# A change to a kernel

A Trainium2 kernel in Tile. Each change is traced through the code before it is run; then its result is given, and at the end why.

## The inputs

From the reference program:

~~~python
kernel_name = 'mk_flamingo_gated_d1_seqx_r8_ee8ec2'
~~~

The reference program's inputs, by name, type and shape:

~~~text
x: float32 [32, 128, 128]
ctx_1024: float32 [32, 128, 128]
g_xattn: float32 [1]
g_ffn: float32 [1]
L0_xattn_Wqkv: float32 [128, 384]
L0_xattn_bqkv: float32 [384]
L0_xattn_Wqkv_aux: float32 [128, 384]
L0_xattn_bqkv_aux: float32 [384]
L0_xattn_Wo: float32 [128, 128]
L0_xattn_bo: float32 [128]
L0_xattn_g: float32 [16]
L0_ffn_gate_w: float32 [64, 128]
L0_ffn_gate_bias: float32 [64]
L0_ffn_We_gate: float32 [64, 128, 64]
L0_ffn_We_up: float32 [64, 128, 64]
L0_ffn_We_down: float32 [64, 64, 128]
L0_ffn_Ws_gate: float32 [128, 64]
L0_ffn_Ws_up: float32 [128, 64]
L0_ffn_Ws_down: float32 [64, 128]
~~~

## The kernel

This version passes the check below. Parts that the changes do not touch are left out, as marked.

~~~python
# ... lines 1 to 13 stand in the diff
PSUM = bass.MemoryType.PSUM
BEHIND = mybir.DependencyInfo(mybir.DependencyClass.NoSync, mybir.DependencyReason.DATA)
AFTER = mybir.DependencyInfo(mybir.DependencyClass.Sync, mybir.DependencyReason.DATA)
P = 128
H = 16
DH = 8
SLOT = 32
MX = 2 * DH
BG = 4
AG = 2
# ... lines 24 to 37 stand in the diff
    tc: tile.TileContext,
    x: bass.AP,
    ctx_1024: bass.AP,
    g_xattn: bass.AP,
    g_ffn: bass.AP,
    Wqkv: bass.AP,
    bqkv: bass.AP,
    Wqkv_aux: bass.AP,
    bqkv_aux: bass.AP,
    Wo: bass.AP,
    bo: bass.AP,
    g_head: bass.AP,
    gate_w: bass.AP,
    gate_bias: bass.AP,
    We_gate: bass.AP,
    We_up: bass.AP,
    We_down: bass.AP,
    Ws_gate: bass.AP,
    Ws_up: bass.AP,
    Ws_down: bass.AP,
    out: bass.AP,
):
    nc = tc.nc
    B, S, D = x.shape
    NBLK = B // BG
    TB = BG * S
    const = ctx.enter_context(tc.tile_pool(name="const", bufs=1))
    keep = ctx.enter_context(tc.tile_pool(name="keep", bufs=1))
    dram = ctx.enter_context(tc.tile_pool(name="dram", bufs=1, space=bass.MemoryType.DRAM))
    ictx = ExitStack()
    lp = ctx.enter_context(tc.tile_pool(name="lp", bufs=2))
    fix = ctx.enter_context(tc.tile_pool(name="fix", bufs=1))
    work = ctx.enter_context(tc.tile_pool(name="work", bufs=2))
    ps_s = ctx.enter_context(tc.tile_pool(name="ps_s", bufs=3, space=PSUM))
    early = ExitStack()
    ps_m = [early.enter_context(tc.tile_pool(name="ps_m", bufs=2, space=PSUM))]
    ps_y = []
    def bank(name):
        return ps_m[-1].tile([P, 512], F32, tag="m", name=name)
    def banks(name):
        return ps_s.tile([P, 2, 512], F32, tag="s", name=name)
    def share_banks():
        early.close()
        ps_m.append(ctx.enter_context(tc.tile_pool(name="ps_m1", bufs=1, space=PSUM)))
        ps_y.append(ctx.enter_context(tc.tile_pool(name="ps_y", bufs=1, space=PSUM)))
    x_sb = [keep.tile([P, BG, D], F32, name=f"x{bg}") for bg in range(NBLK)]
    ctx_sb_of = {}
    def load_x(a):
        bg, h = divmod(a, BG // AG)
        nc.sync.dma_start(
            out=x_sb[bg][:, ts(h, AG), :],
            in_=x[a * AG : (a + 1) * AG].rearrange("b t d -> t b d"),
        )
    def load_context(a):
        if a * AG < B:
            ctx_sb_of[a] = keep.tile([P, AG, D], F32, tag="ctx", name=f"ctx{a}", bufs=2)
            nc.sync.dma_start(
                out=ctx_sb_of[a], in_=ctx_1024[a * AG : (a + 1) * AG].rearrange("b t d -> t b d")
            )
    init = ictx.enter_context(tc.tile_pool(name="init", bufs=1))
    def load_rows(src, n, name, pool=const):
        t = pool.tile([P, n], F32, name=name)
        nc.sync.dma_start(out=t, in_=src.partition_broadcast(P))
        return t
# ... lines 102 to 109 stand in the diff
        rows = bias[off : off + D].rearrange("(g r e) -> r g e", r=2, e=MX)
# ... lines 111 to 116 stand in the diff
    make_identity(nc, ident)
    warm = banks("warm")
    for n in range(WARM):
        nc.tensor.matmul(warm[:, n % 2, 0:P], ident, ident, start=True, stop=True)
    wpad = const.tile([P, 3, 2, 4, SLOT], F32, name="wpad")
    nc.gpsimd.memset(wpad, 0.0)
    mhalf = const.tile([P, BG], F32, name="mhalf")
    nc.gpsimd.memset(mhalf, -0.5)
    blk = init.tile([P, H, DH], F32, name="blk")
    nc.gpsimd.memset(blk, 1.0)
    for base, step, mult in ((0, -DH, 1), (DH - 1, DH, -1)):
        cleared = nc.gpsimd.affine_select(
            out=blk,
            in_=blk,
            compare_op=ALU.is_ge,
            fill=0.0,
            base=base,
# ... lines 134 to 140 stand in the diff
    nc.vector.tensor_reduce(
        mask, blk[:, :, 0].rearrange("p (g j) -> p j g", j=4), AX.X, ALU.add
    )
    nc.scalar.activation(init.tile([1, 1], F32, name="table"), one, AF.Tanh)
    V = nc.vector
    newest = {}
    def follow(inst, engine):
        if engine in newest:
            tc.add_manual_dep(inst.ins, newest[engine], BEHIND)
        return inst
    def ln_stats(src, mv):
        st = work.tile([P, V.BN_STATS_DIM], F32, tag="bnst", name="bnst", bufs=4)
        V.bn_stats(st, src)
        V.bn_aggr(mv, st)
    def ln_scales(mv, n, name):
        rs = work.tile([P, n], F32, tag=f"rs{n}", name=f"rs_{name}")
        nc.gpsimd.tensor_scalar(rs, mv[:, :, 1], EPS, None, ALU.add)
        k = nc.gpsimd.tensor_tensor(rs, rs, mhalf[:, 0:n], ALU.pow)
        newest["POOL"] = k.ins.name
        return rs
    def normalize(engine, dst, src, mv, rs, i):
        return engine.tensor_scalar(
            dst, src, mv[:, i, 0:1], rs[:, i : i + 1], ALU.subtract, ALU.mult
        )
    for n, (w, off) in enumerate(((wqkv_sb, 0), (wqkv_sb, D), (wqkva_sb, D))):
# ... lines 166 to 174 left out
    def clear_values(n):
        k = follow(nc.gpsimd.memset(vpads[n], 0.0), "POOL")
        tc.add_manual_dep(k.ins, cleared.ins.name, BEHIND)
# ... lines 178 to 181 left out
    def copy_some():
        for qk, bd in copies:
            for r in range(2):
                for j in range(2):
                    if j == 0 and ps_y:
                        nc.scalar.mul(bd[:, r, j, :], qk[:, r], mask[:, j : j + 1])
                    else:
                        nc.gpsimd.tensor_scalar(
                            bd[:, r, j, :], qk[:, r], mask[:, j : j + 1], None, ALU.mult
                        )
        copies.clear()
    parts = {}
    def prepare(a):
        bg, h = divmod(a, BG // AG)
        xs = x_sb[bg][:, ts(h, AG), :]
        ctx_sb = ctx_sb_of.pop(a)
        mv = work.tile([P, AG, 2], F32, tag="mv", name=f"mv{a}")
        for i in range(AG):
            ln_stats(xs[:, i, :], mv[:, i, :])
        rs = ln_scales(mv, AG, f"a{a}")
        yield
        xn = lp.tile([P, AG, D], F32, tag="xn", name=f"xn{a}")
# ... lines 204 to 210 stand in the diff
                nc.tensor.transpose(tp[:, ts((1 - n) * AG + i, P)], src[:, i, :], ident)
        nc.scalar.copy(srcT.rearrange("p k s -> p (k s)"), tp)
        load_context(a + 1)
        if a + 2 < 2 * NBLK:
            load_x(a + 2)
        yield
        qkk = [lp.tile([P, 2, AG * S], F32, tag=f"qk{n}", name=f"qk{a}_{n}") for n in range(3)]
        bds = [lp.tile([P, 2, 2, AG * S], F32, tag=f"bd{n}", name=f"bd{a}_{n}") for n in range(3)]
        vs = vpads[a % 2]
        for n, kind in ((1, 0), (0, 0), (2, 1)):
            pp = bank(f"pp{a}_{n}").rearrange("p (r s) -> p r s", r=2)
            for r in range(2):
                nc.tensor.matmul(
                    pp[:, r],
                    wpad[:, n, r].rearrange("p g e -> p (g e)"),
                    srcT[:, kind],
# ... lines 227 to 229 left out
            if a == 0 and n == 1:
                for k in range(WARM // 2):
                    nc.tensor.matmul(warm[:, k % 2, 0:P], ident, ident, start=True, stop=True)
# ... lines 233 to 240 left out
            else:
                for r in range(2):
                    k = nc.scalar.activation(
# ... lines 244 to 246 left out
                        scale=mask[:, 0:1],
# ... lines 248 to 263 left out
        for kind in range(2):
# ... lines 265 to 289 left out
    gw_sb = init.tile([E, D], F32, name="gw_sb")
# ... lines 291 to 294 left out
    bps = banks("bps")
    for n in range(3):
        for r in range(2):
            nc.tensor.matmul(
                bps[:, 0, n * 2 + r : n * 2 + r + 1],
                bpad[:, n, r].rearrange("p g e -> p (g e)"),
                one,
                start=True,
                stop=True,
            )
    V.tensor_copy(bcol.rearrange("p n r -> p (n r)"), bps[:, 0, 0:6])
    for j in range(2):
        V.tensor_scalar(bcolj[:, j], bcol, mask[:, j : j + 1], None, ALU.mult)
    next(steps)
    clear_values(0)
    next(steps)
# ... lines 311 to 316 stand in the diff
    follow(nc.scalar.activation(tgf, gf, AF.Tanh), "ACT")
    follow(
        V.tensor_scalar(gcoef[:, 1, :], gcoef[:, 1, :], HALF, HALF, ALU.mult, ALU.add), "DVE"
    )
    V.tensor_scalar(gcoef[:, 0, :], gcoef[:, 1, :], -1.0, 1.0, ALU.mult, ALU.add)
    for kind, w in enumerate((wqkv_sb, wqkva_sb)):
        V.tensor_tensor(
            wv_sb[:, kind].rearrange("p (h e) -> p h e", e=DH),
            w[:, 2 * D : 3 * D].rearrange("p (h e) -> p h e", e=DH),
            gcoef[:, kind, :].unsqueeze(2).to_broadcast([P, H, DH]),
            ALU.mult,
        )
# ... lines 329 to 334 stand in the diff
                nc.gpsimd.tensor_tensor(
                    cv[:, kind, r].rearrange("p g (j e) -> p g j e", e=DH),
                    bias.rearrange("p (g r j e) -> p r g j e", r=2, j=2, e=DH)[:, r],
                    gcoef[:, kind, :]
                    .rearrange("p (g r j) -> p r g j", r=2, j=2)[:, r]
                    .unsqueeze(3)
                    .to_broadcast([P, 4, 2, DH]),
                    ALU.mult,
                )
        cvs = init.tile([P, D], F32, name="cvs")
        nc.gpsimd.tensor_tensor(
# ... lines 346 to 348 left out
            ALU.add,
        )
        cps = bank("cps")
        nc.tensor.transpose(cps[:, 0:D], cvs, ident)
        nc.tensor.transpose(cps[:, D : D + E], gw_sb, ident[:E, :E])
        cvT = init.tile([P, D], F32, name="cvT")
        V.tensor_copy(cvT, cps[:, 0:D])
        V.tensor_copy(gwT, cps[:, D : D + E])
        bops = bank("bops")
# ... lines 358 to 363 stand in the diff
    wd_sb = keep.tile([P, NPAIR, D], F32, name="wd_sb")
    wsg_sb = keep.tile([P, F], F32, name="wsg_sb")
    wsu_sb = keep.tile([P, F], F32, name="wsu_sb")
    wsd_sb = keep.tile([F, D], F32, name="wsd_sb")
    def load_experts(e0):
        e1, p0 = e0 + 8, e0 // 2
        yield nc.sync.dma_start(
            out=wg_sb[:, e0:e1, :], in_=We_gate[e0:e1].rearrange("e d f -> d e f")
        )
        yield nc.sync.dma_start(
            out=wu_sb[:, e0:e1, :], in_=We_up[e0:e1].rearrange("e d f -> d e f")
        )
        yield nc.sync.dma_start(
            out=wd_sb[:, p0 : p0 + 4, :],
            in_=We_down[e0:e1].rearrange("(p e) f d -> (e f) p d", e=2),
        )
    def load_shared():
        yield nc.sync.dma_start(out=wsg_sb, in_=Ws_gate)
        yield nc.sync.dma_start(out=wsu_sb, in_=Ws_up)
# ... lines 383 to 389 stand in the diff
        qkk, vs, bds = parts[a]
        return b, kind, i, qkk[0], qkk[1 + kind], vs[:, kind], bds[0], bds[1 + kind]
    nm_of = {}
# ... lines 393 to 399 stand in the diff
                p0 = g * SLOT
                mm = nc.tensor.matmul(
                    sp[g // 2][:, g % 2, 2 * r : 2 * r + 2, :],
                    q[p0 : p0 + SLOT, r, ts(i, S)],
                    kbd[p0 : p0 + SLOT, r, :, ts(i, S)],
                    start=True,
                    stop=True,
                )
        reached[u] = mm.ins.name
        for gp in range(2):
            V.tensor_reduce(
                nm[:, :, 2 * gp : 2 * gp + 2, MX].rearrange("p b g -> p g b"),
                sp[gp],
                AX.X,
# ... lines 414 to 416 left out
        nm_of[u] = nm
    qa_of = {}
    def queries(u):
        b, kind, i, q, k, v, qbd, kbd = unit_parts(u)
        nm = nm_of.pop(u)
# ... lines 422 to 433 left out
    def softmax(u):
        b, kind, i, q, k, v, qbd, kbd = unit_parts(u)
        qa = qa_of.pop(u)
        st = [banks(f"st{u}_{gp}").rearrange("p g (n s) -> p g n s", s=S) for gp in range(2)]
        for r in range(2):
            for g in range(4):
                p0 = g * SLOT
                nc.tensor.matmul(
                    st[g // 2][:, g % 2, 2 * r : 2 * r + 2, :],
                    k[p0 : p0 + SLOT, r, ts(i, S)],
                    qa[p0 : p0 + SLOT, r],
# ... lines 445 to 448 left out
        for gp in range(2):
            pt = work.tile([P, 2, 4, S], F32, tag="pt", name=f"pt{u}_{gp}", bufs=3)
            nc.scalar.activation(pt, st[gp], AF.Exp, scale=1.0 / math.sqrt(DH))
            p_of[u].append(pt)
    osb_of = {}
    def values(u):
        b, kind, i, q, k, v, qbd, kbd = unit_parts(u)
        pt = p_of.pop(u)
        op = bank(f"op{u}").rearrange("p (n s) -> p n s", s=S)
        for r in range(2):
            for j in range(2):
                for g in range(4):
                    nc.tensor.matmul(
                        op[g * SLOT : (g + 1) * SLOT, r],
                        v[:, i, g, 2 * r + j, :],
                        pt[g // 2][:, g % 2, 2 * r + j, :],
                        start=j == 0,
# ... lines 466 to 472 stand in the diff
        ot = bank(f"ot{b}")
        for n in range(4):
            nc.tensor.transpose(ot[:, ts(n, S)], osb[:, n, :], ident)
# ... lines 476 to 482 stand in the diff
            rd.unsqueeze(3).to_broadcast([P, H, 2, DH]),
            ALU.mult,
        )
        return at.rearrange("p n j e -> p (n j e)")
    def mix(b, af):
        mt = bank(f"mt{b}")
        for kind in range(2):
            nc.tensor.matmul(
                mt[:, 0:S], af[:, ts(kind, D)], ident, start=kind == 0, stop=kind == 1
            )
        msb = work.tile([P, S], F32, tag="msb", name=f"msb{b}")
        nc.scalar.copy(msb, mt[:, 0:S])
        return msb
    def project(b, msb):
        bg, i = divmod(b, BG)
        yp = bank(f"yp{b}")
        nc.tensor.matmul(yp[:, 0:D], msb, wo_sb, start=True, stop=True)
# ... lines 500 to 510 stand in the diff
            if i == 1:
                yield False
        yield True
# ... lines 514 to 520 stand in the diff
        lg = bank(f"lg{t}")
        for i in range(BG):
            nc.tensor.matmul(lg[:, ts(i, E)], xt[:, ts(i, P)], gwT, start=True, stop=True)
        s = new([BG, E], "sc")
# ... lines 525 to 533 stand in the diff
        yield False
        v = sb.rearrange("p t (g m) -> p (t g) m", g=NG)
        G = BG * NG
        hi, lo = new([G, 4], "hi4"), new([G, 4], "lo4")
        V.tensor_tensor(hi, v[:, :, 0:4], v[:, :, 4:8], ALU.max)
        V.tensor_tensor(lo, v[:, :, 0:4], v[:, :, 4:8], ALU.min)
        for m in (2, 1):
            h2, l2, mn = new([G, m], f"hi{m}"), new([G, m], f"lo{m}"), new([G, m], f"mn{m}")
# ... lines 542 to 546 left out
            if m == 2:
                yield False
        gs = new([BG, NG], "gs")
        V.tensor_tensor(gs.rearrange("p t g -> p (t g)"), hi[:, :, 0], lo[:, :, 0], ALU.add)
        yield False
        other = gs.unsqueeze(2).to_broadcast([P, BG, NG, NG])
        own = gs.unsqueeze(3).to_broadcast([P, BG, NG, NG])
        gt, eq = new([BG, NG, NG], "gt"), new([BG, NG, NG], "eq")
        V.tensor_tensor(gt, other, own, ALU.is_gt)
        V.tensor_tensor(eq, other, own, ALU.is_equal)
        yield False
        V.tensor_tensor(eq, eq, lower.unsqueeze(1).to_broadcast([P, BG, NG, NG]), ALU.mult)
        V.tensor_tensor(gt, gt, eq, ALU.add)
        yield False
        gm = new([G], "gm")
        V.tensor_reduce(gm, gt.rearrange("p t i j -> p (t i) j"), AX.X, ALU.add)
        V.tensor_scalar(gm, gm, float(TG), None, ALU.is_lt)
        pen = new([G], "pen")
        V.tensor_scalar(pen, gm, BIG, -BIG, ALU.mult, ALU.add)
        yield False
        V.tensor_tensor(v, v, gm.unsqueeze(2).to_broadcast([P, G, E // NG]), ALU.mult)
        V.tensor_tensor(v, v, pen.unsqueeze(2).to_broadcast([P, G, E // NG]), ALU.add)
        yield False
        sel = new([BG, E], "sel")
        for i in range(BG):
            top = rt.tile([P, TOPK], F32, tag="top", name=f"top{t}_{i}", bufs=4)
            V.max(top, sb[:, i, :])
            V.match_replace(sel[:, i, :], top, sb[:, i, :], -3.3e38)
# ... lines 575 to 581 stand in the diff
        V.tensor_reduce(den, tw, AX.X, ALU.add)
        V.tensor_scalar(den, den, 1e-20, None, ALU.add)
# ... lines 584 to 625 stand in the diff
            sums[t] = ps_y[0].tile([P, TB], F32, tag="y", name=f"y{t}")
        nc.tensor.matmul(
            sums[t],
            wd_sb[:, n, :] if n < NPAIR else wsd_sb,
            h if n < NPAIR else h[0:F],
            start=n == NPAIR,
            stop=n == NPAIR - 1,
        )
        if n == NPAIR - 1:
            ysb = hp.tile([P, TB], F32, tag="th", name=f"ysb{t}", bufs=3)
            w = TB // 2 if t == NBLK - 1 else TB
            for k in range(TB // w):
                nc.scalar.activation(
                    ysb[:, ts(k, w)], sums[t][:, ts(k, w)], AF.Identity, scale=tgf
                )
            ended.append((t, ysb, w // P))
    ended = []
    def finish(t, ysb, w):
        yt = bank(f"yt{t}")
        for k in range(BG // w):
            for i in range(k * w, (k + 1) * w):
                nc.tensor.transpose(yt[:, ts(i, P)], ysb[:, ts(i, P)], ident)
            xs = x_sb[t][:, ts(k, w), :]
            V.tensor_tensor(
                xs.rearrange("p t d -> p (t d)"),
                yt[:, ts(k, w * P)],
                xs.rearrange("p t d -> p (t d)"),
                ALU.add,
            )
# ... lines 655 to 669 stand in the diff
    takes_bank = False
    outputs = iter(())
    def route_some(n, free=False):
        nonlocal routed, takes_bank
        for _ in range(n):
            if not routing or takes_bank and not free:
                return
            free = False
            takes_bank = next(routing[0], None)
            if takes_bank is None:
                routing.pop(0)
                routed += 1
                if routed == 1:
                    share_banks()
    def use_bank():
        if ended:
            finish(*ended.pop(0))
        else:
            route_some(1, True)
    def output(b, osb):
        at = divide(b, osb)
        yield
        msb = mix(b, at)
        yield
        project(b, msb)
        if b % BG == BG - 1:
            routing.append(route(b // BG))
    def more(it):
        next(it, None)
    tc_order = ExitStack()
    tc_order.enter_context(
        tc.manual_schedule(
            engines={
                mybir.EngineType.PE,
                mybir.EngineType.Activation,
                mybir.EngineType.DVE,
                mybir.EngineType.Pool,
# ... lines 707 to 713 stand in the diff
        if u % UA == 0 and 0 < u:
            steps = prepare(u // UA + 1) if u < NU - UA else iter(())
        mixed = bool(ps_y)
        if 0 <= u - 1 < NU:
            queries(u - 1)
        if u == 0:
            first, steps = steps, prepare(1)
            more(steps)
            more(steps)
        if u < NU:
            scores_max(u)
        if u == 0:
            finish_gates()
            more(first)
            ictx.close()
# ... lines 729 to 734 stand in the diff
                in_=lower,
                compare_op=ALU.is_gt,
                fill=0.0,
                base=0,
                pattern=[[1, NG], [-1, NG]],
# ... lines 740 to 747 stand in the diff
            more(steps)
            copy_some()
        osb = values(u - 2) if 0 <= u - 2 < NU else None
        if osb is not None:
            outputs = output((u - 2) // 2, osb)
        if 0 <= u - 1 < NU:
            softmax(u - 1)
        if not mixed:
            more(outputs)
            route_some(1)
            if k == 0 < u:
                more(steps)
            if u:
                more(steps)
            copy_some()
            route_some(2)
            if k % 2 == 0:
                use_bank()
            continue
        add_up()
        if k % 2 == 0:
            more(outputs)
        elif k == 1:
            more(steps)
# ... lines 772 to 778 stand in the diff
        elif k == 2:
            more(steps)
        else:
            use_bank()
# ... lines 783 to 789 stand in the diff
        else:
            more(steps)
# ... lines 792 to 811 stand in the diff
    "x",
    "ctx_1024",
    "g_xattn",
    "g_ffn",
    "L0_xattn_Wqkv",
    "L0_xattn_bqkv",
    "L0_xattn_Wqkv_aux",
# ... lines 819 to 832 left out
def kernel(**inputs):
# ... lines 834 to 840 left out
    for name in _INS:
        a = _np.ascontiguousarray(inputs[name])
        arrays[f"in_{name}_dram"] = a
        args.append(
            nc.dram_tensor(
# ... lines 846 to 848 left out
    for i, (shape, dtype) in enumerate(_OUTS):
        dt = _mybir.dt.from_np(_np.dtype(dtype))
        args.append(nc.dram_tensor(f"out_{i}_dram", shape, dt, kind="ExternalOutput").ap())
# ... lines 852 to 856 left out
~~~

## The check

Each version is built for the chip and then run in the instruction-level simulator with its race detector on. The run must end, and the outputs must be finite and agree with the reference within bounds. A version can fail by a data race, a semaphore race, a deadlock, NaN or inf, wrong values, a read of memory that it has not written, or a refusal by the build. The simulator fills memory that was never written with NaN and refuses most reads of bytes that still belong to an earlier tile. Tile gives a tile its slot at its first write; tiles of one tag take their slots in the order in which the code first writes them, while other ready work may be reordered; a deadlock over slots is found when the kernel is built.

## Change 1, to the kernel above

~~~diff
--- before.py
+++ after.py
@@ -1,13 +1,16 @@
 import math
 from contextlib import ExitStack
 from functools import partial
+from itertools import islice
 import concourse.bass as bass
 import concourse.tile as tile
 from concourse import mybir
-from concourse.bass import ts
+from concourse.bass import IndirectOffsetOnAxis, ds, ts
 from concourse.masks import make_identity
 from concourse._compat import with_exitstack
 F32 = mybir.dt.float32
+I32 = mybir.dt.int32
+U32 = mybir.dt.uint32
 AF = mybir.ActivationFunctionType
 ALU = mybir.AluOpType
 AX = mybir.AxisListType
@@ -24,14 +27,23 @@
 E = 64
 F = 64
 NPAIR = E // 2
-PQ = 2
+PQ = 1
+S0 = 1
+ROUNDS = (3, 3)
+DUE = 46
+MORE = 9
 LAG = 2
 WARM = 16
 NG, TG, TOPK = 8, 4, 8
+EG = E // NG
+GP = EG // 2
+ST = 128
+QS = 4
 ROUTE_SCALE = 2.5
 HALF = 0.5
 BIG = 3.0e38
 EPS = 1e-5
+ROUND = 12582912.0
 @with_exitstack
 def gated_block_kernel(
     ctx: ExitStack,
@@ -102,8 +114,8 @@
     bpad = init.tile([1, 3, 2, 4, SLOT], F32, name="bpad")
     nc.vector.memset(bpad, 0.0)
     nc.vector.memset(bpad[:, 1:3, :, :, MX : MX + 1], 1.0)
-    wqkv_sb = const.tile([P, 3 * D], F32, name="wqkv_sb")
-    wqkva_sb = const.tile([P, 3 * D], F32, name="wqkva_sb")
+    wqkv_sb = init.tile([P, 3 * D], F32, name="wqkv_sb")
+    wqkva_sb = init.tile([P, 3 * D], F32, name="wqkva_sb")
     load_x(0)
     nc.scalar.dma_start(out=wqkv_sb, in_=Wqkv)
     for n, (bias, off) in enumerate(((bqkv, 0), (bqkv, D), (bqkv_aux, D))):
@@ -111,6 +123,21 @@
         nc.sync.dma_start(out=bpad[:, n, :, :, 0:MX], in_=rows.unsqueeze(0))
     nc.scalar.dma_start(out=wqkva_sb, in_=Wqkv_aux)
     load_context(0)
+    NW = D + E
+    NT = [-(-(n * TB * TG // ST + NG - 1) // QS) * QS for n in ROUNDS]
+    NQ = [n // QS for n in NT]
+    xslot = [dram.tile([n * ST, NW], F32, tag=f"xs{c}", name=f"xslot{c}") for c, n in enumerate(NT)]
+    yslot = [dram.tile([n * ST, D], F32, tag=f"ys{c}", name=f"yslot{c}") for c, n in enumerate(NT)]
+    S1 = S0 + sum(ROUNDS)
+    zero = keep.tile([P, NW], F32, name="zero")
+    nc.gpsimd.memset(zero, 0.0)
+    def clear_slots():
+        for c, n in enumerate(NT):
+            rows = xslot[c].rearrange("(a p r) d -> a p r d", p=P, r=8)
+            for a in range(n * ST // P // 8):
+                yield nc.sync.dma_start(
+                    out=rows[a], in_=zero.unsqueeze(1).to_broadcast([P, 8, NW])
+                )
     one = init.tile([1, 1], F32, name="one")
     nc.vector.memset(one, 1.0)
     ident = const.tile([P, P], F32, name="ident")
@@ -134,7 +161,7 @@
             pattern=[[step, H], [0, DH]],
             channel_multiplier=mult,
         )
-    nmpads = [fix.tile([P, 4, 4, SLOT], F32, name=f"nm{n}") for n in range(3)]
+    nmpads = [fix.tile([P, 4, 4, SLOT], F32, name=f"nm{n}") for n in range(2)]
     for t in nmpads:
         nc.vector.memset(t, 0.0)
     mask = const.tile([P, 4], F32, name="mask")
@@ -204,7 +231,7 @@
         for i in range(AG):
             normalize(nc.gpsimd if a else V, xn[:, i, :], xs[:, i, :], mv, rs, i)
         yield
-        srcT = lp.tile([P, 2, AG * S], F32, tag="srcT", name=f"srcT{a}")
+        srcT = lp.tile([P, 2, AG * S], F32, tag="srcT", name=f"srcT{a}", bufs=1)
         tp = bank(f"tp{a}")
         for n, src in enumerate((ctx_sb, xn)):
             for i in range(AG):
@@ -311,6 +338,7 @@
     next(steps)
     tgx = const.tile([P, 1], F32, name="tgx")
     tgf = const.tile([P, 1], F32, name="tgf")
+    tgf2 = const.tile([P, 1], F32, name="tgf2")
     gcoef = init.tile([P, 2, H], F32, name="gcoef")
     follow(nc.scalar.activation(gcoef[:, 1, :], gh, AF.Tanh, scale=HALF), "ACT")
     follow(nc.scalar.activation(tgx, gx, AF.Tanh), "ACT")
@@ -329,6 +357,7 @@
     next(steps)
     def finish_gates():
         V.tensor_scalar(wo_sb, wo_sb, tgx, None, ALU.mult)
+        V.tensor_scalar(tgf2, tgf, 2.0, None, ALU.mult)
         cv = init.tile([P, 2, 2, 4, MX], F32, name="cv")
         for kind, bias in enumerate((bv_bc, bva_bc)):
             for r in range(2):
@@ -358,6 +387,40 @@
         nc.tensor.matmul(bops[:, 0:D], cvT, wo_sb, start=True, stop=True)
         V.scalar_tensor_tensor(tgbo, bo_bc, tgx, bops[:, 0:D], ALU.mult, ALU.add)
     gwT = const.tile([P, E], F32, name="gwT")
+    ones = const.tile([P, P], F32, name="ones")
+    before = const.tile([P, P], F32, name="before")
+    number = const.tile([P, NG], F32, name="number")
+    tcol = const.tile([P, 1], F32, name="tcol")
+    def count_tables():
+        nc.gpsimd.memset(ones, 1.0)
+        nc.gpsimd.affine_select(
+            out=before,
+            in_=ones,
+            compare_op=ALU.is_gt,
+            fill=0.0,
+            base=0,
+            pattern=[[1, P]],
+            channel_multiplier=-1,
+        )
+        nc.gpsimd.iota(
+            number, [[1, NG]], base=0, channel_multiplier=0, allow_small_or_imprecise_dtypes=True
+        )
+        nc.gpsimd.iota(
+            tcol, [[P, 1]], base=0, channel_multiplier=1, allow_small_or_imprecise_dtypes=True
+        )
+        for c in range(len(ROUNDS)):
+            for k in state[c]:
+                nc.gpsimd.memset(state[c][k], 0.0)
+    place, table, state = [], [], []
+    for c, n in enumerate(ROUNDS):
+        place.append(keep.tile([P, n * BG, TG], U32, name=f"place{c}"))
+        table.append(keep.tile([1, P], I32, name=f"table{c}"))
+        state.append(
+            {
+                k: keep.tile([P, w], F32, tag=f"st_{k}{c}", name=f"{k}{c}")
+                for k, w in (("cnt", NG), ("tiles", NG), ("off", NG), ("used", 1), ("owner", NG))
+            }
+        )
     lower = const.tile([P, NG, NG], F32, name="lower")
     wg_sb = keep.tile([P, E, F], F32, name="wg_sb")
     wu_sb = keep.tile([P, E, F], F32, name="wu_sb")
@@ -383,7 +446,10 @@
         yield nc.sync.dma_start(out=wsd_sb, in_=Ws_down)
     weight_loads = [partial(load_experts, e0) for e0 in range(0, E, 8)] + [load_shared]
     mv2 = [keep.tile([P, BG, 2], F32, tag=f"mv2_{i}", name=f"mv2_{i}") for i in range(NBLK)]
-    w_dram = [dram.tile([E, TB], F32, tag=f"wd{t}", name=f"w_dram{t}") for t in range(NBLK)]
+    w_dram = {
+        t: dram.tile([E, TB], F32, tag=f"wd{t}", name=f"w_dram{t}")
+        for t in (*range(S0), *range(S1, NBLK))
+    }
     def unit_parts(u):
         b, kind = divmod(u, 2)
         a, i = divmod(b, AG)
@@ -393,7 +459,7 @@
     reached = {}
     def scores_max(u):
         b, kind, i, q, k, v, qbd, kbd = unit_parts(u)
-        nm = nmpads[u % 3]
+        nm = nmpads[u % 2]
         sp = [banks(f"sp{u}_{gp}").rearrange("p g (n s) -> p g n s", s=S) for gp in range(2)]
         for r in range(2):
             for g in range(4):
@@ -466,7 +532,7 @@
                         stop=j == 1,
                     )
         if kind == 0:
-            osb_of[b] = work.tile([P, 4, S], F32, tag="osb", name=f"osb{b}")
+            osb_of[b] = work.tile([P, 4, S], F32, tag="osb", name=f"osb{b}", bufs=1)
         nc.scalar.copy(osb_of[b][:, 2 * kind : 2 * kind + 2, :], op[:, 0:2])
         return osb_of.pop(b) if kind else None
     def divide(b, osb):
@@ -476,7 +542,7 @@
         oh = ot.rearrange("p (n e) -> p n e", e=SLOT)
         rd = work.tile([P, H, 2], F32, tag="rd", name=f"rd{b}")
         V.reciprocal(rd, oh[:, :, MX : MX + 2])
-        at = work.tile([P, H, 2, DH], F32, tag="at", name=f"at{b}")
+        at = work.tile([P, H, 2, DH], F32, tag="at", name=f"at{b}", bufs=1)
         V.tensor_tensor(
             at,
             oh[:, :, 0:MX].rearrange("p n (j e) -> p n j e", e=DH),
@@ -500,11 +566,19 @@
         V.tensor_tensor(x_sb[bg][:, i, :], yp[:, 0:D], x_sb[bg][:, i, :], ALU.add)
         ln_stats(x_sb[bg][:, i, :], mv2[bg][:, i, :])
     xT = {}
+    scatters = [[] for _ in ROUNDS]
+    to_scatter = []
+    def scatter_some(n):
+        for _ in range(min(n, len(to_scatter))):
+            f, *a = to_scatter.pop(0)
+            f(*a)
     def route(t):
         def new(shape, tag):
             return rt.tile([P, *shape], F32, tag=tag, name=f"{tag}_{t}")
         rs = ln_scales(mv2[t], BG, f"r{t}")
-        xn = new([BG, D], "xn2")
+        sparse = S0 <= t < S1
+        row = rt.tile([P, BG, NW], F32, tag="row", name=f"row{t}", bufs=2)
+        xn = row[:, :, 0:D]
         yield False
         for i in range(BG):
             normalize(nc.gpsimd, xn[:, i, :], x_sb[t][:, i, :], mv2[t], rs, i)
@@ -514,7 +588,7 @@
         tp = bank(f"xtp{t}")
         for i in range(BG):
             nc.tensor.transpose(tp[:, ts(i, P)], xn[:, i, :], ident)
-        xt = rt.tile([P, TB], F32, tag="xT", name=f"xT{t}", bufs=2)
+        xt = rt.tile([P, TB], F32, tag="xTs" if sparse else "xT", name=f"xT{t}")
         xT[t] = xt
         nc.scalar.copy(xt, tp)
         yield True
@@ -525,9 +599,19 @@
         sf = s.rearrange("p t e -> p (t e)")
         nc.scalar.activation(sf, lg[:, 0 : BG * E], AF.Exp, scale=-1.0)
         yield False
+        if sparse:
+            h = hidden(t, NPAIR)
+            yield False
         V.tensor_scalar(sf, sf, 1.0, None, ALU.add)
         V.reciprocal(s[:, 0:2], s[:, 0:2])
-        yield False
+        yield sparse
+        if sparse:
+            y = bank(f"sh{t}")
+            for i in range(BG):
+                nc.tensor.matmul(y[:, ts(i, D)], h[0:F, ts(i, P)], wsd_sb, start=True, stop=True)
+            xs = x_sb[t].rearrange("p t d -> p (t d)")
+            V.scalar_tensor_tensor(xs, y, tgf, xs, ALU.mult, ALU.add)
+            yield False
         V.reciprocal(s[:, 2:4], s[:, 2:4])
         sb = new([BG, E], "sb")
         V.tensor_tensor(sb, s, gb_bc.unsqueeze(1).to_broadcast([P, BG, E]), ALU.add)
@@ -575,7 +659,7 @@
             if i % 2:
                 yield False
         V.tensor_tensor(sel, sel, sb, ALU.not_equal)
-        tw = new([BG, E], "tw")
+        tw = row[:, :, D:NW]
         V.tensor_tensor(tw, sel, s, ALU.mult)
         yield False
         den = new([BG], "den")
@@ -584,42 +668,266 @@
         V.reciprocal(den, den)
         yield False
         V.tensor_tensor(tw, tw, den.unsqueeze(2).to_broadcast([P, BG, E]), ALU.mult)
-        V.tensor_scalar(tw, tw, HALF * ROUTE_SCALE, None, ALU.mult)
+        V.tensor_scalar(tw, tw, ROUTE_SCALE * (HALF if t < S1 else 1.0), None, ALU.mult)
+        if sparse:
+            yield from find_places(t, gm, row, new)
+            return
         yield True
         wp = bank(f"wp{t}")
         for i in range(BG):
             nc.tensor.transpose(wp[0:E, ts(i, P)], tw[:, i, :], ident)
-        wT = rt.tile([E, TB], F32, tag="wT", name=f"wT{t}")
-        nc.scalar.copy(wT, wp[0:E, :])
-        nc.sync.dma_start(out=w_dram[t], in_=wT)
-        load_weights(t, 0)
+        wT = rt.tile([P, TB], F32, tag="wT", name=f"wT{t}")
+        nc.scalar.copy(wT[0:E], wp[0:E, :])
+        nc.sync.dma_start(out=w_dram[t], in_=wT[0:E])
+    def find_places(t, gm, row, new):
+        c = 0
+        while t - S0 >= sum(ROUNDS[: c + 1]):
+            c += 1
+        t0 = S0 + sum(ROUNDS[:c])
+        st = state[c]
+        sel = gm.rearrange("p (t g) -> p t g", g=NG)
+        pf = new([BG, NG], "pf")
+        V.tensor_copy(pf[:, 0], sel[:, 0])
+        for i in range(1, BG):
+            V.tensor_tensor(pf[:, i], pf[:, i - 1], sel[:, i], ALU.add)
+        yield True
+        pp = bank(f"pos{t}")[:, 0 : (BG + 1) * NG].rearrange("p (t e) -> p t e", e=NG)
+        nc.tensor.matmul(pp[:, 0:BG], before, sel, start=True, stop=False)
+        nc.tensor.matmul(pp[:, 1:BG], ones, pf[:, 0 : BG - 1], start=False, stop=True)
+        nc.tensor.matmul(pp[:, BG], ones, pf[:, BG - 1], start=True, stop=True)
+        yield False
+        pos = new([BG + 1, NG], "pos")
+        V.tensor_copy(pos, pp)
+        nxt, up, more = new([NG], "nxt"), new([NG], "up"), new([NG], "more")
+        V.tensor_tensor(nxt, pos[:, BG], st["cnt"], ALU.add)
+        V.tensor_scalar(up, nxt, 1.0 / ST, 0.5 - 0.5 / ST, ALU.mult, ALU.add)
+        V.tensor_scalar(up, up, ROUND, None, ALU.add)
+        V.tensor_scalar(up, up, ROUND, None, ALU.subtract)
+        V.tensor_tensor(more, up, st["tiles"], ALU.subtract)
+        end, base = new([NG], "end"), new([NG], "base")
+        V.tensor_tensor_scan(end, ones[:, 0:NG], more, st["used"], ALU.mult, ALU.add)
+        V.tensor_tensor(base, end, more, ALU.subtract)
+        yield False
+        offn, thr, shift, diff = (new([NG], k) for k in ("offn", "thr", "shift", "diff"))
+        V.tensor_tensor(offn, base, st["tiles"], ALU.subtract)
+        V.tensor_scalar(offn, offn, float(ST), None, ALU.mult)
+        V.scalar_tensor_tensor(thr, st["tiles"], float(ST), st["cnt"], ALU.mult, ALU.subtract)
+        V.tensor_tensor(shift, st["cnt"], offn, ALU.add)
+        V.tensor_tensor(diff, st["off"], offn, ALU.subtract)
+        yield False
+        def every(a):
+            return a.unsqueeze(1).to_broadcast([P, BG, NG])
+        key, low = new([BG, NG], "key"), new([BG, NG], "low")
+        V.tensor_tensor(low, pos[:, 0:BG], every(thr), ALU.is_lt)
+        V.tensor_tensor(key, pos[:, 0:BG], every(shift), ALU.add)
+        V.tensor_tensor(low, low, every(diff), ALU.mult)
+        V.tensor_tensor(key, key, low, ALU.add)
+        V.scalar_tensor_tensor(key, key, 1.0, sel, ALU.add, ALU.mult)
+        yield False
+        tops = new([BG, TOPK], "tops")
+        for i in range(BG):
+            V.max(tops[:, i, :], key[:, i, :])
+        i0 = (t - t0) * BG
+        V.tensor_scalar(place[c][:, i0 : i0 + BG, :], tops[:, :, 0:TG], -1.0, None, ALU.add)
+        def scatter(i, r):
+            k = nc.gpsimd.indirect_dma_start(
+                out=xslot[c],
+                out_offset=IndirectOffsetOnAxis(ap=place[c][:, i0 + i, r : r + 1], axis=0),
+                in_=row[:, i, :],
+                in_offset=None,
+            ).ins
+            tc.declare_no_dep(k, group=f"scatter{c}", reason="a place holds one token")
+            tc.add_to_no_dep_group(f"scatter{c}", k)
+            scatters[c].append(k.name)
+        yield False
+        to_scatter.extend((scatter, i, r) for i in range(BG) for r in range(TG))
+        V.scalar_tensor_tensor(diff, more, 0.0, diff, ALU.is_gt, ALU.mult)
+        V.tensor_tensor(st["off"], st["off"], diff, ALU.subtract)
+        V.tensor_copy(st["cnt"], nxt)
+        V.tensor_copy(st["tiles"], up)
+        V.tensor_copy(st["used"], end[:, NG - 1 : NG])
+        own = st["owner"]
+        V.scalar_tensor_tensor(own, base, tcol, own, ALU.is_le, ALU.add)
+        V.scalar_tensor_tensor(own, end, tcol, own, ALU.is_gt, ALU.add)
+        if t + 1 < t0 + ROUNDS[c]:
+            return
+        owner, oc = new([NG], "ownr"), new([1], "oc")
+        V.scalar_tensor_tensor(owner, own, float(ROUNDS[c]), number, ALU.subtract, ALU.mult)
+        V.tensor_reduce(oc, owner, AX.X, ALU.add)
+        yield True
+        orow = bank(f"orow{c}")
+        nc.tensor.matmul(orow[0:1, 0:P], oc, ident, start=True, stop=True)
+        V.tensor_copy(table[c], orow[0:1, 0:P])
     cws = {}
     def load_weights(t, n):
-        cw = hp.tile([P, PQ, TB], F32, tag="cw", name=f"cw{t}_{n}", bufs=3)
-        rows = w_dram[t].rearrange("(n p e) t -> n e p t", p=PQ, e=2)
+        cw = hp.tile([P, TB], F32, tag="cw", name=f"cw{t}_{n}", bufs=3)
         for e in range(2):
             nc.sync.dma_start(
-                out=cw[e * F : (e + 1) * F], in_=rows[n, e].partition_broadcast(F)
+                out=cw[e * F : (e + 1) * F], in_=w_dram[t][2 * n + e].partition_broadcast(F)
             )
         cws[t, n] = cw
+    def shaped(h, gate):
+        return h if len(gate.shape) == 2 else h.rearrange("p (e f) -> p e f", e=EG)
+    def silu_times(name, m, gu, gate, alone, h):
+        th = hp.tile([P, TB], F32, tag="th", name=f"th{name}", bufs=3)
+        if alone:
+            nc.scalar.activation(th[0:m], gu[0:m, 0], AF.Silu)
+        else:
+            nc.scalar.activation(th[0:m], gu[0:m, 0], AF.Tanh, scale=HALF)
+            V.scalar_tensor_tensor(th[0:m], th[0:m], 1.0, gu[0:m, 0], ALU.add, ALU.mult)
+        V.tensor_tensor(th[0:m], gu[0:m, 1], th[0:m], ALU.mult)
+        if gate is None:
+            nc.gpsimd.tensor_scalar(h[0:m], th[0:m], 1.0 if alone else HALF, None, ALU.mult)
+        elif alone:
+            V.tensor_tensor(shaped(h, gate), shaped(th, gate), gate, ALU.mult)
+        else:
+            nc.gpsimd.tensor_tensor(shaped(h, gate), shaped(th, gate), gate, ALU.mult)
+        return h
     def hidden(t, n):
         m = P if n < NPAIR else F
-        if n % PQ == 0 and n < NPAIR and (n // PQ + 1) * PQ < NPAIR:
-            load_weights(t, n // PQ + 1)
+        if n == NPAIR and not S0 <= t < S1:
+            for k in range(2):
+                load_weights(t, k)
+        elif n + 2 < NPAIR:
+            load_weights(t, n + 2)
         gu = banks(f"gu{t}_{n}")
         for i, (wr, ws) in enumerate(((wg_sb, wsg_sb), (wu_sb, wsu_sb))):
             lhsT = wr[:, 2 * n : 2 * n + 2, :].rearrange("p e f -> p (e f)") if n < NPAIR else ws
             nc.tensor.matmul(gu[0:m, i], lhsT, xT[t], start=True, stop=True)
-        th = hp.tile([P, TB], F32, tag="th", name=f"th{t}_{n}", bufs=3)
-        nc.scalar.activation(th[0:m], gu[0:m, 0], AF.Tanh, scale=HALF)
-        V.scalar_tensor_tensor(th[0:m], th[0:m], 1.0, gu[0:m, 0], ALU.add, ALU.mult)
-        V.tensor_tensor(th[0:m], gu[0:m, 1], th[0:m], ALU.mult)
-        h = hp.tile([P, TB], F32, tag="h", name=f"h{t}_{n}", bufs=LAG + 1)
-        if n < NPAIR:
-            nc.gpsimd.tensor_tensor(h, th, cws[t, n // PQ][:, n % PQ, :], ALU.mult)
+        gate = cws.pop((t, n)) if n < NPAIR else None
+        if S0 <= t < S1:
+            h = rt.tile([P, TB], F32, tag="wT", name=f"hs{t}")
         else:
-            nc.gpsimd.tensor_scalar(h[0:m], th[0:m], HALF, None, ALU.mult)
-        return h
+            h = hp.tile([P, TB], F32, tag="h", name=f"h{t}_{n}", bufs=LAG + 1)
+        return silu_times(f"{t}_{n}", m, gu, gate, alone, h)
+    rows_of, parts_of = {}, {}
+    def load_rows_of(c, q):
+        if q >= NQ[c]:
+            return
+        xq = rt.tile([P, QS, NW], F32, tag="xq", name=f"xq{c}_{q}")
+        k = nc.sync.dma_start(
+            out=xq,
+            in_=xslot[c][q * QS * P : (q + 1) * QS * P].rearrange("(a p) d -> p a d", p=P),
+        ).ins
+        for name in scatters[c]:
+            tc.add_manual_dep(k, name, AFTER)
+        rows_of[c, q] = xq
+    def begin_tiles(c, q):
+        xq = rows_of.pop((c, q))
+        v = [
+            nc.tensor.value_load(
+                table[c][0:1, q * QS + a : q * QS + a + 1], min_val=0, max_val=NG - 1
+            )
+            for a in range(QS)
+        ]
+        tp = banks(f"xq{c}_{q}t")
+        for a in range(QS):
+            nc.tensor.transpose(tp[:, 0, ts(a, P)], xq[:, a, 0:D], ident)
+        for a in range(QS):
+            w = xq[:, a, D:NW].rearrange("p (g e) -> p g e", e=EG)
+            nc.tensor.matmul(
+                tp[:, 1, ts(a, EG)],
+                ident,
+                w[:, ds(v[a], 1), :].rearrange("p o e -> p (o e)"),
+                start=True,
+                stop=True,
+            )
+        xt = rt.tile([P, QS * P], F32, tag="xqT", name=f"xqT{c}_{q}", bufs=2)
+        nc.scalar.copy(xt, tp[:, 0])
+        wq = rt.tile([P, QS, EG], F32, tag="wq", name=f"wq{c}_{q}", bufs=2)
+        nc.scalar.copy(wq.rearrange("p a e -> p (a e)"), tp[:, 1, 0 : QS * EG])
+        parts_of[c, q] = [xt, wq, v, None]
+    def group_hidden(c, q, n):
+        if n == 0:
+            parts_of[c, q][3] = alone
+        xt, wq, v, later = parts_of[c, q]
+        gu = banks(f"gu{c}_{q}_{n}")
+        for i, w in enumerate((wg_sb, wu_sb)):
+            w = w.rearrange("p (g e) f -> p g (e f)", g=NG)
+            nc.tensor.matmul(
+                gu[:, i],
+                xt[:, ts(n, P)],
+                w[:, ds(v[n], 1), :].rearrange("p o f -> p (o f)"),
+                start=True,
+                stop=True,
+            )
+        h = hp.tile([P, TB], F32, tag="h", name=f"h{c}_{q}_{n}", bufs=LAG + 1)
+        gate = wq[:, n, :].unsqueeze(2).to_broadcast([P, EG, F])
+        return silu_times(f"{c}_{q}_{n}", P, gu, gate, later, h)
+    def group_turn(c, q, n, h):
+        ht = banks(f"ht{c}_{q}_{n}")
+        for p in range(GP):
+            nc.tensor.transpose(ht[:, 0, ts(p, P)], h[:, ts(p, P)], ident)
+        hs = rt.tile([P, GP * P], F32, tag="hT", name=f"hT{c}_{q}_{n}", bufs=2)
+        nc.scalar.copy(hs, ht[:, 0])
+        return hs
+    def group_down(c, q, n, hs):
+        if n == 0:
+            sums[c, q] = ps_y[0].tile([P, TB], F32, tag="y", name=f"y{c}_{q}")
+        xt, wq, v, later = parts_of[c, q]
+        w = wd_sb.rearrange("p (g n) d -> p g n d", g=NG)
+        for p in range(GP):
+            nc.tensor.matmul(
+                sums[c, q][:, ts(n, D)],
+                hs[:, ts(p, P)],
+                w[:, ds(v[n], 1), p, :].rearrange("p o d -> p (o d)"),
+                start=p == 0,
+                stop=p == GP - 1,
+            )
+        if n < QS - 1:
+            return
+        yo = hp.tile([P, QS * D], F32, tag="th", name=f"yo{c}_{q}", bufs=3)
+        nc.scalar.activation(yo, sums[c, q], AF.Identity, scale=tgf2 if later else tgf)
+        nc.sync.dma_start(
+            out=yslot[c][q * QS * P : (q + 1) * QS * P].rearrange("(a p) d -> p a d", p=P),
+            in_=yo.rearrange("p (a d) -> p a d", a=QS),
+        )
+        del parts_of[c, q]
+        if q == NQ[c] - 1:
+            to_gather.extend([None] * 6 + list(gathers(c)))
+    to_gather = []
+    def gather_some(n):
+        while to_gather and n:
+            n -= 1
+            f = to_gather.pop(0)
+            while f and not f():
+                f = to_gather.pop(0) if to_gather else None
+    def gathers(c):
+        t0 = S0 + sum(ROUNDS[:c])
+        def gather(k, n, r):
+            if n == r == 0:
+                k["yg"] = work.tile([P, 2, TG, D], F32, tag="pt", name=f"yg{c}_{k['i']}", bufs=3)
+            nc.gpsimd.indirect_dma_start(
+                out=k["yg"][:, n, r, :],
+                out_offset=None,
+                in_=yslot[c],
+                in_offset=IndirectOffsetOnAxis(
+                    ap=place[c][:, 2 * k["i"] + n, r : r + 1], axis=0
+                ),
+            )
+            return True
+        def add(k):
+            yg = k["yg"]
+            V.tensor_tensor(yg[:, :, 0:2], yg[:, :, 0:2], yg[:, :, 2:4], ALU.add)
+            V.tensor_tensor(yg[:, :, 0], yg[:, :, 0], yg[:, :, 1], ALU.add)
+            t, i = divmod(t0 * BG + 2 * k["i"], BG)
+            xs = x_sb[t][:, i : i + 2, :]
+            V.tensor_tensor(xs, yg[:, :, 0], xs, ALU.add)
+            b0 = t * BG + i
+            nc.sync.dma_start(out=out[b0 : b0 + 2].rearrange("b t d -> t b d"), in_=xs)
+            return False
+        last = None
+        for i in range(ROUNDS[c] * BG // 2):
+            k = {"i": i}
+            for n in range(2):
+                for r in range(TG):
+                    yield partial(gather, k, n, r)
+                if n == 0 and last:
+                    yield partial(add, last)
+            last = k
+        yield lambda: True
+        yield lambda: True
+        yield partial(add, last)
     sums = {}
     def down(t, n, h):
         if n == NPAIR:
@@ -655,15 +963,54 @@
             b0 = t * BG + k * w
             nc.sync.dma_start(out=out[b0 : b0 + w].rearrange("b t d -> t b d"), in_=xs)
     waiting = []
-    todo = [(t, n) for t in range(NBLK) for n in (NPAIR, *range(NPAIR))]
+    todo = [("all", t, n) for t in range(S0) for n in (NPAIR, *range(NPAIR))]
+    for c in range(len(ROUNDS)):
+        for q in range(NQ[c]):
+            for n in range(GP):
+                todo.append(("part", c, q, n))
+    todo += [("all", t, n) for t in range(S1, NBLK) for n in (NPAIR, *range(NPAIR))]
     routed = 0
+    alone = False
+    clock = 0
+    begun = {}
+    def round_begins():
+        nonlocal clock
+        clock += 1
+        for c in range(len(ROUNDS)):
+            if routed < S0 + sum(ROUNDS[: c + 1]) or to_scatter and c not in begun:
+                continue
+            at = clock - begun.setdefault(c, clock)
+            if at == 1:
+                load_rows_of(c, 0)
+            elif at == 4:
+                begin_tiles(c, 0)
+                load_rows_of(c, 1)
+    def ready(job):
+        if job[0] == "all":
+            return job[1] < routed
+        return job[1] in begun and clock - begun[job[1]] >= 7
     def pair():
-        if todo and todo[0][0] < routed:
-            t, n = todo.pop(0)
-            waiting.append((t, n, hidden(t, n)))
+        if todo and ready(todo[0]):
+            kind, *job = todo.pop(0)
+            if kind == "all":
+                waiting.append((job, hidden(*job)))
+            else:
+                waiting.append((job, group_hidden(*job)))
+                c, q, n = job
+                if n == 0 and q + 1 < NQ[c]:
+                    begin_tiles(c, q + 1)
+                    load_rows_of(c, q + 2)
+    turned = []
     def add_up(lag=LAG):
+        if turned:
+            job, hs = turned.pop()
+            group_down(*job, hs)
         if len(waiting) > lag:
-            down(*waiting.pop(0))
+            job, h = waiting.pop(0)
+            if len(job) == 2:
+                down(*job, h)
+            else:
+                turned.append((job, group_turn(*job, h)))
     NU = 2 * B
     UA = 2 * AG
     routing = []
@@ -707,7 +1054,30 @@
             }
         )
     )
+    clear = clear_slots()
+    credit = 0.0
+    def plan(u):
+        nonlocal credit
+        if not todo or not ready(todo[0]):
+            return ()
+        if todo[0][0] == "all":
+            left, due = sum(j[:2] == todo[0][:2] for j in todo), DUE
+        else:
+            left, due = sum(j[:2] == todo[0][:2] for j in todo), NU + MORE
+        credit += min(4.0, left / max(1, due - u))
+        n = int(credit)
+        credit -= n
+        return ((), (1,), (0, 2), (0, 1, 2), (0, 1, 2, 3))[n]
+    def some_pair(there):
+        if there:
+            pair()
+        scatter_some(1)
+        round_begins()
+        gather_some(1)
     for u in range(NU + 5):
+        if 10 <= u:
+            for k in islice(clear, 1):
+                tc.add_manual_dep(k.ins, reached[min(u, NU) - 1], AFTER)
         if 1 <= u <= len(weight_loads):
             for k in weight_loads[u - 1]():
                 tc.add_manual_dep(k.ins, reached[u - 1], AFTER)
@@ -729,6 +1099,7 @@
             rt = ctx.enter_context(tc.tile_pool(name="rt", bufs=1))
             hp = ctx.enter_context(tc.tile_pool(name="hp", bufs=2))
             clear_values(1)
+            count_tables()
             nc.gpsimd.memset(lower, 1.0)
             nc.gpsimd.affine_select(
                 out=lower,
@@ -740,8 +1111,9 @@
                 channel_multiplier=0,
             )
         k = u % UA
+        turns = plan(u) if mixed else ()
         if mixed:
-            pair()
+            some_pair(0 in turns)
         elif k % 2 == 0:
             more(outputs)
         else:
@@ -772,7 +1144,7 @@
         else:
             use_bank()
         route_some(2)
-        pair()
+        some_pair(1 in turns)
         add_up()
         if k % 2:
             more(outputs)
@@ -783,7 +1155,7 @@
         if k == 0:
             more(steps)
         route_some(1)
-        pair()
+        some_pair(2 in turns)
         add_up()
         if k % 2 == 0:
             more(outputs)
@@ -792,20 +1164,24 @@
         if k == 0:
             more(steps)
         route_some(1)
-        pair()
+        some_pair(3 in turns)
         if k == 3:
             more(steps)
         elif k % 2 == 0:
             use_bank()
         copy_some()
         add_up()
+    alone = True
     while todo:
-        pair()
+        some_pair(True)
         add_up()
         use_bank()
-        route_some(1)
+        route_some(2)
+        if todo and todo[0][0] == "all":
+            gather_some(1)
     while waiting:
         add_up(0)
+    gather_some(len(to_gather))
     finish(*ended.pop())
     tc_order.close()
 _INS = [
~~~

### Trace

1. The diff in order.
- Constants: `PQ = 1`, `S0 = 1`, `ROUNDS = (3, 3)`, and slot sizes.
- `wqkv_sb` and `wqkva_sb` move to `init`.
- DRAM `xslot`/`yslot`, `zero` and `clear_slots` are new.
- `nmpads` goes from 3 to 2. `srcT`, `osb` and `at` go to one buffer.
- `tgf2`, `count_tables`, `place`, `table` and `state` are new.
- `route` gains `row`, tag `xTs`, an inline shared expert and `find_places`, with indirect scatters.
- `load_weights` works per pair; `silu_times` has an `alone` form.
- Group path: `xq`, `xqT`, `wq`, `hT`, register-indexed weights, `yslot`, gathers into tag `pt`.
- `todo`, `round_begins`, `ready`, `plan`, `some_pair` and the tail loop change.

2. Single-buffer tags. `queries(u-1)` precedes `scores_max(u)`, which writes `nmpads[u % 2]`, last read by `queries(u-2)`. `osb` of b is read by `divide` in the same odd u, before `values` of b+1 first writes. `at` goes to `mix` one u later; the next `at` comes two later. `srcT1` is written on the third advance of `prepare(1)`, after the only `more(first)`. The value-projection lines of `prepare` are left out; nothing printed contradicts this order.

3. Does a moved weight outlive `init`? Printed uses are the `wpad` build and `wv_sb`, both before `ictx.close()`.

4. Slots. Taking 128 tokens per row and B = 32, a round has 3·512·4/128 = 48 tiles, +7 = 55, rounded to 56, so `NT=[56,56]`, `NQ=[14,14]`. Ceilings over 8 groups add at most 7, so at most 55 are used. The clears are 7 per round, one per u from 10: round 0 at 10..16, round 1 at 17..23. Block 1 is complete only after b=7 (u about 18), and block 4 after u = 40. The clears come first, and both write the same tracked DRAM tile. The no-dep group names scatters only; places are distinct.

5. Place arithmetic. `before[p,i]` is 1 for i>p, giving exclusive ranks. The second matmul adds `ones` times earlier columns with `start=False` on columns whose bits the first set. The third starts on fresh columns; by the Trainium skill's PSUM page it clears bits and not data, and the others are finished. `up`: n=0 gives 0.496→0, n=128 gives 1.496→1, n=129 gives 1.504→2. Ranks below `thr` use the old offset, the rest `offn`; `off` changes only where `more`>0. Exactly four groups are selected because ties go through `lower`, so four keys are nonzero and `tops[:, :, 0:TG]` minus 1 are valid rows, at most 7167.

6. Owner table. Each block adds 1 per group to a tile outside [base,end) and 2 inside. Minus 3 and times `number` gives the group; unused tiles get 0. The register range 0..7 holds. `state`, `ones`, `number` and `tcol` are written by `count_tables` at u=0.

7. Scale. Before `alone`, `th` is 2·silu, weights carry HALF, and the scale is `tgf`. In a quad begun under `alone`, silu with halved weights uses `tgf2`. Block 7 has full weights and runs after round 1 in the tail, where `alone` is true. `parts_of[...][3]` fixes the choice per quad. This agrees.

8. Can `xq`, one buffer, deadlock when round 1 starts while a round 0 quad waits? `load_rows_of(1,0)` needs `begin_tiles(0,13)` issued, which is job 49 of 56. Count the route of block 6: `project(27)` at u=58, third gap. Bank steps need `use_bank`, at k=3 first, k=0 second and last, k=2 last. Advances, once the route of block 5 has ended at u=60: 1-4 at u=60, 5 at 62, 6-7 at 63, 8-11 at 64, 12-15 at 65, 16-20 at 66, 21-25 at 67, 26 (scatters queued) and 27 at 68. Three scatters issue by loop end, leaving 13, so round 1 begins at tail trip 13.

9. Round 0 by then. Block 3 has the same phase 24 earlier: queued at u=44, empty at 48, ready near 49, planned from 50. `left/(73-u)` gives about 2.4 a trip, so about 46 jobs by u=69. Thirteen tail trips pop the remaining ten. Job 49 is long past, and `xqT`/`wq` (two buffers) are free for `begin_tiles(1,0)`. No cycle.

10. Within a round: at job n=0 of q, `begin_tiles(q+1)` reads `xq`, then `load_rows_of(q+2)` rewrites it. `xqT` for q+1 takes the second slot; q-1's last job was popped earlier. `row` has two buffers: 16 scatters at four per u finish before the row of t+2. `xT0` is finished by DUE 46, before block 7's `xT`. `cw`: pairs 0, 1, 2 outstanding, and pair 3 waits on pair 0, whose use is already issued.

11. Ordering of slot reads. Each `load_rows_of` adds a Sync dependency on all 48 scatters of the round; `round_begins` requires `to_scatter` empty, so the list is complete. The Trainium skill's DMA page says two DMAs on one engine are unordered and completion semaphores are needed; these edges are of that kind. Gathers read the tracked `yslot` after every quad is written.

12. Gathers use tag `pt` at 1024 floats, equal to `pt`, in the tail where no softmax remains. The add for pair i comes after four gathers of pair i+1: two of three buffers live. The last `gather_some(len(...))` drains the list. `ended` holds block 7 once the waiting loop runs `down(7,31)`. `turned` is empty by then because the last jobs are dense.

13. PSUM: 6+1+1 = 8 banks. `sums` in one bank starts column ranges in sequence, each finished before the next. The `hs` transpose order (e f) matches `wd_sb`.

14. SBUF: about 19 KiB is given back (cw 6, wqkv 3, nm, srcT, osb, xn2 2 each, at and tw 1 each) and about 21 KiB added (row 6, xq 3, xqT 4, hT 4, the rest small). Net growth is small; the total cannot be formed because tile lines are left out.

15. Operands: GpSimd touches only SBUF and DRAM. `place` is U32 and `table` I32 on partition 0. Indirect DMA is on GpSimd, as the skill's DMA page requires.

16. Forecast: no fault is found. The riskiest new access is the single `xq` buffer across rounds, closed by `to_scatter and c not in begun`, with the small space growth as the remaining doubt. A pass is expected.

Verdict before the run: it passes the check (chance of passing: 76 in 100).

### Result

The version deadlocked.

~~~text
DeadlockException: Deadlock detected!
Tile ctx10_3511 (needed by I-3512, InstDMACopy from kernel.py::106) is waiting for a slot of tag 'ctx' of pool 'keep' (bufs=2); all of that tag's slots are held by ctx8_2610, ctx9_3072.
Tile nt26_2746 (needed by I-2747, InstMatmult from kernel.py::490) is waiting for a slot of tag 'm' of pool 'ps_m1' (bufs=1); all of that tag's slots are held by pos1_2738.
Tile cw0_13_2948 (needed by I-2949, InstDMACopy from kernel.py::765) is waiting for a slot of tag 'cw' of pool 'hp' (bufs=3); all of that tag's slots are held by cw0_10_2620, cw0_11_2714, cw0_12_2827.
If the tiles on a line above must be live at the same time, raise bufs= for their tag or give some of them another tag.
  line 1228, in kernel: with _tile.TileContext(nc) as tc:
~~~

## Trying a fix

The second line of the message is decisive: `nt26` needs the only slot of tag `m` in `ps_m1`, and `pos1` holds it. In `find_places(1, ...)`, `bank(f"pos{t}")` and its three matmuls are one routing step, but `V.tensor_copy(pos, pp)`, the only read, stands behind `yield False`. `use_bank()` issues that step at the end of one `u`; `queries(u - 1)` of the next then takes `nt26` before any `route_some`. The copy that would free `pos1` is later in the fixed DVE order, likely behind work that needs `nt26`. PE stops, so the `ctx8` and `cw0_10` readers behind it never run and the other two lines follow. The change added this split. The copy has to be issued in the bank's own step, as `xtp`, `lg`, `sh`, `wp` and `orow` do; a second buffer would need a ninth bank.

~~~diff
--- before.py
+++ after.py
@@ -696,7 +696,7 @@
         nc.tensor.matmul(pp[:, 1:BG], ones, pf[:, 0 : BG - 1], start=False, stop=True)
         nc.tensor.matmul(pp[:, BG], ones, pf[:, BG - 1], start=True, stop=True)
-        yield False
         pos = new([BG + 1, NG], "pos")
         V.tensor_copy(pos, pp)
+        yield False
         nxt, up, more = new([NG], "nxt"), new([NG], "up"), new([NG], "more")
         V.tensor_tensor(nxt, pos[:, BG], st["cnt"], ALU.add)
~~~

The read of `pp` now precedes every later `bank(...)`, so the single `m` slot is free without waiting on later code. The number of yields, the arithmetic and the space stay the same, and the other printed routing banks are already read in their own step. The remaining risk is a second fault that the deadlock hid, in the scatters, the register-indexed tiles or the gathers, none of which has run yet. A pass is likelier than not. Chance of passing: 77 in 100.

The patched version passed the check.

The run confirms that the early copy removes the deadlock; the patched version was not run on a chip. It cures the fault for the check and gives up only the pause between the matmuls and the copy. That `nt26` belongs to `queries` rests on left-out lines, and "readers behind it" is loose: the printed reader of `cw0_10` is a Pool multiply in `silu_times`. Taking this bank from `ps_s` with `banks` is another place, untested.

## Why change 1 failed

The deciding rule comes from the code and the message together: where a tag has one slot and the engines keep the written order, a tile's last reader must not stand behind work that waits for the next tile of that tag. Here `queries(u - 1)` is followed by `scores_max(u)`, whose `V.tensor_reduce` needs matmuls behind that of `nt26` on PE and stands before the copy of `pos1` on DVE. Writing the last reader before the next tile's first write rules this out. Before the change, the routing steps that took a bank also read it before their next `yield`, so no routing bank stayed open while attention code took the slot.

On a chip. The build stops while the instructions are being ordered, so no program exists and nothing reaches a chip.

The trace in hindsight. Steps 5 and 13 both visited this bank. Step 5 tested the arithmetic and written bits of the three matmuls, and step 13 counted "6+1+1 = 8 banks". Neither asked who may take the one `ps_m1` slot across `yield False`. Printed code showed the danger: `ps_m1` has `bufs=1`, `route_some` returns after its count, and `takes_bank` holds back routing steps alone, not `divide`, `mix`, `project` or `finish`, which call `bank` too.

Step 8 tabulated the advances of `route`, but only to decide when `xq` is reused. Step 9's "No cycle" rests on `xq`, `xqT` and `wq`. Step 16 then named `xq` as the riskiest access and left the `pos` bank out; its forecast of a pass was false. The same table of advances made for block 1, set beside the bank users between them, would have shown the open slot.

To carry over. When a generator step gains a tile of a tag with one slot under a fixed engine order, look at each `yield` before its last reader. If another user of that tag can be issued there, write the last reader before that `yield`, or show that nothing ahead of the reader waits for the other user.
